# A change to a kernel

A Trainium2 kernel in raw Bass. Each change is traced through the code before it is run; then its result is given, and at the end why.

## The inputs

From the reference program:

~~~python
kernel_name = 'mk_conv_seq_d4_conv_nchw192_r4_7481a6'
~~~

The reference program's inputs, by name, type and shape:

~~~text
x: float32 [16, 48, 16, 16]
L0_conv_en_g: float32 [48]
L0_conv_en_b: float32 [48]
L0_conv_n1_g: float32 [6, 48]
L0_conv_n1_b: float32 [6, 48]
L0_conv_qkv_w: float32 [6, 144, 48]
L0_conv_qkv_b: float32 [6, 144]
L0_conv_proj_w: float32 [6, 48, 48]
L0_conv_proj_b: float32 [6, 48]
L0_conv_rpb: float32 [6, 225, 6]
L0_conv_n2_g: float32 [6, 48]
L0_conv_n2_b: float32 [6, 48]
L0_conv_fc1_w: float32 [6, 192, 48]
L0_conv_fc1_b: float32 [6, 192]
L0_conv_fc2_w: float32 [6, 48, 192]
L0_conv_fc2_b: float32 [6, 48]
L0_conv_fn_g: float32 [48]
L0_conv_fn_b: float32 [48]
L0_conv_conv_w: float32 [48, 48, 3, 3]
L1_conv_norm1_g: float32 [48]
L1_conv_norm1_b: float32 [48]
L1_conv_w_sed: float32 [16, 48, 48]
L1_conv_proj_w: float32 [48, 48]
L1_conv_proj_b: float32 [48]
L1_conv_norm2_g: float32 [48]
L1_conv_norm2_b: float32 [48]
L1_conv_fc1_w: float32 [48, 192]
L1_conv_fc1_b: float32 [192]
L1_conv_fc2_w: float32 [192, 48]
L1_conv_fc2_b: float32 [48]
L2_conv_w1: float32 [12, 48]
L2_conv_gamma: float32 [12]
L2_conv_beta: float32 [12]
L2_conv_running_mean: float32 [12]
L2_conv_running_var: float32 [12]
L2_conv_w2: float32 [432, 12]
L2_conv_b2: float32 [432]
L2_conv_bias: float32 [48]
L3_conv_W_in: float32 [96, 48]
L3_conv_W_dw: float32 [96, 1, 3, 3]
L3_conv_b_dw: float32 [96]
L3_conv_W_xd: float32 [16, 96]
L3_conv_W_w: float32 [1152, 16]
L3_conv_W_l: float32 [384, 16]
L3_conv_W_u: float32 [384, 16]
L3_conv_W_d: float32 [384, 16]
L3_conv_w_m: float32 [4]
L3_conv_grn_gamma: float32 [96]
L3_conv_grn_beta: float32 [96]
L3_conv_ln_w: float32 [96]
L3_conv_ln_b: float32 [96]
L3_conv_W_out: float32 [48, 96]
~~~

## The kernel

This version passes the check below. Parts that the changes do not touch are left out, as marked.

~~~python
import numpy as np
from contextlib import ExitStack
import concourse.bass as bass
from concourse import mybir
from concourse.alu_op_type import AluOpType as ALU
F32 = mybir.dt.float32
BF16 = mybir.dt.bfloat16
ACT = mybir.ActivationFunctionType
AX = mybir.AxisListType
B, C, IMG = 16, 48, 16
HEADS, HD, BLOCKS, MLP = 6, 8, 6, 192
N = 64
CHUNK_B = 2
CHUNKS = B // CHUNK_B
EMBED = ((0, 1), (1, 4), (4, 8))
FIN_BANK, CONV_BANK, BACK_BANK = (0, 1, 2, 3, 2, 3, 2, 3), (0, 1, 4, 5), (6, 2, 7, 3)
SLOTS = BLOCKS * CHUNKS
TILES = 4
SC = HEADS * N
HP = HEADS // 2
VW = 2 * HD
VO = SC // HD + HEADS
PADW = IMG + 2
EPS, GATE_EPS = 1e-5, 1e-7
W_Q, W_K, W_V, W_1A, W_1B, W_PROJ, W_2B, W_2A, W_B2, W_GB = (int(n) for n in np.cumsum(
    [0, 120, 120, 96, 128, 128, 96, 96, 48, 48]))
W_COLS = W_GB + 4
WIN = 113
KA = C + 1
T_OFF = [0, 384, 1152, 1536, 2304, 2688]
T_COLS = 3456
L_OFF = [0, 384, 1920, 2304, 3840, 4224]
L_COLS = 5760
V_PROJ, V_PB, V_PCM, V_F1A, V_F1B, V_F2A, V_F2B, V_GA, V_GC, V_FB, V_YB = (int(n) for n in np.cumsum(
    [0, 192, 48, 256, 128, 128, 48, 112, 4, 2, 2]))
L1_COLS = V_YB + 2
DIN, G, HB = 96, 3, 3 * 512
LINE = 18 * 2
Q_XD, Q_OUT, Q_ONE, Q_IND, Q_BDW, Q_LN, Q_GRN, Q_WM, Q_MASK = (int(n) for n in np.cumsum(
    [0, 3 * 128, 6 * 112, 128, 4, 3, 6, 6, 4]))
L3_COLS = Q_MASK + 2
PIECES = ((0, 1024), (1024, HB))
U_W1, U_W2, U_BN, U_B2, U_BIAS = (int(n) for n in np.cumsum([0, 64, 4 * 112, 4, 4]))
L2_COLS = U_BIAS + 1
# ... lines 45 to 51 stand in the diff
PX_BANK = (4, 5, 6, 7, 6, 7, 6, 7)
Y_ADDED = [16 * (2 * u + 1 - u // 4) for u in range(7)]
class Step:
    pass
def build(nc, x_tok, wpack, rpb_raw, mask_in, ident_in, ident2_in, en_in, fn_in,
          conv_in, sed_in, sign_in, l1_in, l2_in,
          front_in, taps_in, gates_in, l3_in, spread_in, out):
    with ExitStack() as ctx:
        def sb(name, shape, dt=F32):
            return ctx.enter_context(nc.sbuf_tensor(name, shape, dt))
        l01_memory, l0_memory, l1_memory = (ctx.enter_context(ExitStack()) for _ in range(3))
        def l01(name, shape, dt=F32):
            return l01_memory.enter_context(nc.sbuf_tensor(name, shape, dt))
        def l1(name, shape, dt=F32):
            return l1_memory.enter_context(nc.sbuf_tensor(name, shape, dt))
        def l0(name, shape, dt=F32):
            return l0_memory.enter_context(nc.sbuf_tensor(name, shape, dt))
        def sem(name):
            return ctx.enter_context(nc.semaphore(name))
        def sems(name, n):
            return [sem(f"{name}{i}") for i in range(n)]
        def psum(name, banks):
            return ctx.enter_context(nc.psum_tensor(name, [128, banks, 512], F32))
        sc_bank, hid_bank = [psum("scores_a", 2), psum("scores_b", 2)], psum("wide", 2)
        y_bank, z_bank = psum("narrow", 1), psum("last", 1)
        ident = sb("ident", [128, 128])
        ident2 = sb("ident2", [128, 128], BF16)
        minus = sb("minus", [128, 128], BF16)
        a2 = sb("a2", [64 + C, 8, PADW, PADW])
        front_w = sb("front_w", [64 + C, DIN])
        taps_w = sb("taps_w", [64 + C, 6, DIN])
        gates_w = sb("gates_w", [128, 6 * 4 * DIN], BF16)
        l3w = sb("l3w", [128, L3_COLS])
        spread = sb("spread", [16, 4, 128])
        l2w = sb("l2w", [128, L2_COLS])
        neg_half8 = sb("neg_half8", [128, 16])
        half8 = sb("half8", [128, 8])
        gate_eps = sb("gate_eps", [128, 1])
        sed_w = l01("sed_w", [128, 6 * 768])
        rpb_sb = sed_w[0:N, 0:T_COLS]
        ypad = l01("ypad", [64 + C, B, PADW, PADW])
        conv_w = l01("conv_w", [64 + C, 6, 64])
        signs = l01("signs", [128, 288])
        l1w = l01("l1w", [128, L1_COLS])
        en_gb = l0("en_gb", [128, 2, C])
        fn_gb = l0("fn_gb", [120, 5])
        neg_half = l0("neg_half", [128, 16])
        perms = l0("perms", [128, 2, 128])
        wts = l0("wts", [128, BLOCKS, W_COLS])
        wmean = l0("wmean", [128, 6])
        bias_hm = l0("bias_hm", [128, T_COLS], BF16)
        bias_lm = l0("bias_lm", [128, L_COLS], BF16)
        x_all = l0("x_all", [128, CHUNKS, TILES, C])
        sqe = l0("sqe", [128, 16, C + 1])
        ste = l0("ste", [128, 4, CHUNKS * TILES])
        sqf, stf = l0("sqf", [128, TILES, C + 1]), l0("stf", [128, 2, TILES])
        zf = l0("zf", [128, 4, TILES, 64])
        st = []
        for s in range(2):
            t = Step()
            t.za, t.zb = l0(f"za{s}", [128, TILES, 64]), l0(f"zb{s}", [128, TILES, 64])
            t.sqa, t.sqb = l0(f"sqa{s}", [128, TILES, C + 1]), l0(f"sqb{s}", [128, TILES, C + 1])
            t.sta, t.stb = l0(f"sta{s}", [128, 2, TILES]), l0(f"stb{s}", [128, 2, TILES])
            t.xa, t.xb = l0(f"xa{s}", [128, 256]), l0(f"xb{s}", [128, 256])
            t.q = l0(f"q{s}", [120, 256])
            t.k = l0(f"k{s}", [120, 3, 256])
# ... lines 118 to 153 left out
        guess = sb("guess", [128, HB])
# ... lines 155 to 193 left out
        dve_step, sed_done, h_ready, proj1_done, fc1_done, g1_ready, fc2_done, yb_ready, y2_ready = (sem(n) for n in (
            "dve_step", "sed_done", "h_ready", "proj1_done", "fc1_done", "g1_ready", "fc2_done", "yb_ready", "y2_ready"))
# ... lines 196 to 204 left out
        y_added, recip_done, guess_ready, y_final = (sem(n) for n in (
            "y_added", "recip_done", "guess_ready", "y_final"))
# ... lines 207 to 270 left out
        def _(pool):
# ... lines 272 to 341 left out
            pool.memset(gate_eps[:], GATE_EPS).then_inc(late_set, 1)
# ... lines 343 to 413 left out
        def _(dve):
# ... lines 415 to 714 left out
                xc = chunk(xc1, e).rearrange("p t c -> p (t c)")
                step(dve.tensor_tensor(xc, B8[4 + e][:, 0:8 * C], xc, ALU.add))
            def second_normal(k):
                e = PAIR_ORDER[k]
                dve.wait_ge(rstd_ready, 4 + k + 1)
                dve.tensor_tensor(chunk(z2, e)[:, :, 0:C], chunk(xc1, e), b8(st1[:, e, 3]), ALU.mult).then_inc(norm_ready, 1)
            def take_map(e):
                dve.wait_ge(conv_done, e + 1)
                dve.tensor_copy(y2[:, 2 * e:2 * e + 2, :].rearrange("p b k -> p (b k)"), B8[CONV_BANK[e]][:]).then_inc(dve_maps, 1)
            take_map(1)
            for e in range(2):
                first_norm(e)
                first_normal(e)
            w = l1w[:, V_PROJ:V_PCM].rearrange("p (g c) -> p g c", c=C)
            step(dve.tensor_reduce(pmean[:], w, AX.X, ALU.add))
            dve.scalar_tensor_tensor(w, pmean[:].unsqueeze(2).to_broadcast([128, 5, C]), -1.0 / C, w, ALU.mult, ALU.add).then_inc(pb_ready, 1)
            dve.wait_ge(pb_ready, 1)
            step(dve.tensor_scalar(minus[:], ident[:], -1.0, None, ALU.mult))
            step(dve.tensor_tensor(taps_w[:], taps_w[:], front_w[:].unsqueeze(1).to_broadcast([64 + C, 6, DIN]), ALU.mult))
            take_map(3)
            for e in (2, 3):
                first_norm(e)
            for e in (2, 3):
                first_normal(e)
            dve.wait_ge(ld_gates, 16)
            for g in (4, 5):
                cols = graw[:, g * 4 * DIN:(g + 1) * 4 * DIN].rearrange("p (d c) -> p d c", d=4)
                step(dve.tensor_tensor(cols, cols, l3w[:, Q_WM:Q_WM + 4].unsqueeze(2).to_broadcast([128, 4, DIN]), ALU.mult))
            step(dve.tensor_copy(gpart[0][:], graw[:]))
            step(dve.scalar_tensor_tensor(graw[:], gpart[0][:], l3w[:, Q_MASK:Q_MASK + 1], graw[:], ALU.mult, ALU.add))
            step(dve.tensor_copy(gpart[1][:], graw[:]))
            step(dve.scalar_tensor_tensor(gates_w[:], gpart[1][:], l3w[:, Q_MASK + 1:Q_MASK + 2], graw[:], ALU.mult, ALU.add))
            add_projected(0)
            variance_1(0)
            for e in PAIR_ORDER[1:]:
                add_projected(e)
            second_normal(0)
            for k in (1, 2, 3):
                variance_1(PAIR_ORDER[k])
                if k > 1:
                    second_normal(k - 1)
            second_normal(3)
            def second_maps(k):
                e = PAIR_ORDER[k]
                dve.wait_ge(y2_ready, e + 1)
                dve.wait_ge(fc2_done, k + 1)
                step(dve.tensor_tensor(x2_pair(e), B8[e][0:64 + C, :].rearrange("p (i y x) -> p i y x", i=4, x=4),
                                       y2[0:64 + C, 2 * e:2 * e + 2, :].rearrange("p b (y x i) -> p i (b y) x", x=4, i=4), ALU.add))
                dve.tensor_reduce(pooled[:, 2 * e:2 * e + 2], x2[:, 2 * e:2 * e + 2, :, 1:1 + IMG], AX.XY, ALU.add).then_inc(pooled_ready, 1)
            def tap_weights(k):
                e = PAIR_ORDER[k]
                dve.wait_ge(wt_done, k + 1)
                dve.tensor_tensor(wt2[:, :, 2 * e:2 * e + 2], B8[POOL_BANK[k]][0:112, 8:16].rearrange("p (t b) -> p t b", t=4),
                                  l2w[0:112, U_B2:U_B2 + 4].unsqueeze(2).to_broadcast([112, 4, 2]), ALU.add).then_inc(wt_ready, 1)
            def row_taps(k):
                j0 = 2 * PAIR_ORDER[k]
                dve.wait_ge(wt_ready, k + 1)
                for tap in range(3):
                    for j in (j0, j0 + 1):
                        if tap:
                            dve.wait_ge(a_ready, 6 * k + 2 * tap - 1 + j - j0)
                        else:
                            dve.wait_ge(a_begun, 2 * k + j - j0 + 1)
                        dve.scalar_tensor_tensor(a2[:, j, 2:17, 1:17], x2[:, j, 0:15, tap:tap + 16], wt2[:, tap, j:j + 1],
                                                 a2[:, j, 2:17, 1:17], ALU.mult, ALU.add).then_inc(a_ready, 1)
            dve.wait_ge(late_set, 5)
            second_maps(0)
# ... lines 782 to 789 stand in the diff
            tap_weights(3)
            row_taps(2)
            row_taps(3)
            dve.wait_ge(a_ready, 24)
            def middle_px(c):
                dve.wait_ge(px_rest, c + 1)
                dve.tensor_copy(xb[32:64, c, :], B8[PX_BANK[c]][32:64, :]).then_inc(xb_mid, 1)
            def first_magnitudes():
                for g in range(G):
                    cols = slice(512 * g, 512 * (g + 1))
                    for k in (1, 2):
                        dve.wait_ge(first_abs, 2 * g + k)
                        dve.tensor_copy(gate[0][:, k, cols], B8[k][:]).then_inc(first_copied, 1)
                    for k in (1, 2):
                        if k == 2:
                            dve.wait_ge(first_added, 2 * g + 1)
                        dve.tensor_tensor(gsum[0][:, cols], gsum[0][:, cols], mag[k - 1][:, cols], ALU.add).then_inc(first_added, 1)
            def by_step(ap):
                return ap.rearrange("p (x k) -> p x k", x=16)
            def seen(hb, d, g):
                v = by_step((x3, x3t)[d % 2][:, hb, 512 * g:512 * (g + 1)])
                return v[:, ::-1] if d > 1 else v
            def states(g):
                return hst[:, :, g, 2:LINE - 2]
            def neighbours(x):
                row = hst[:, x, :, 0:32]
                return bass.AP(row.tensor, row.offset, [row.ap[0], [2, 3], [LINE, G], [1, 32]])
            def at_step(ap, x):
                return ap.rearrange("p (g x k) -> p g x k", g=G, x=16)[:, :, x]
            def unit(u):
                hb, d = u // 4, u % 4
                if u == 0:
                    first_magnitudes()
                sums = gsum[u % 2]
                for i in range(6):
                    g = i // 2
                    if i == 1 and d and u > 1:
                        dve.wait_ge(y_added, (Y_ADDED[u - 1] if d > 1 else Y_ADDED[u - 2]) - 16)
                    dve.wait_ge(lud_done, 9 * u + i + 1)
# ... lines 829 to 837 stand in the diff
                    dve.wait_ge(late_set, 10)
                for s in range(1, 8):
                    if s > 1:
                        dve.wait_ge(dve_step, chain[0] - 1)
                    for n in range(2):
                        if s > 1 and n:
                            dve.wait_ge(dve_step, chain[0] - 1)
                        x = 8 * n + s
                        gates = gate[u % 2][:].rearrange("p k (g x q) -> p k g x q", g=G, x=16)[:, :, :, x]
                        dve.tensor_tensor(prod[:, n], gates, neighbours(x - 1), ALU.mult).then_inc(dve_step, 1)
                        chain[0] += 1
                    for k in range(4):
                        for n in range(2):
                            dve.wait_ge(dve_step, chain[0] - 1)
                            x = 8 * n + s
                            t0, h = prod[:, n, 0], hst[:, x, :, 2:LINE - 2]
                            if k < 2:
                                op = dve.tensor_tensor(t0, t0, prod[:, n, 1 + k], ALU.add)
                            elif k == 2:
                                op = dve.tensor_tensor(t0, t0, at_step(sums[:], x), ALU.mult)
                            else:
                                op = dve.tensor_tensor(h, h, t0, ALU.subtract)
                            op.then_inc(dve_step, 1)
                            chain[0] += 1
                dve.wait_ge(dve_step, chain[0])
                if u:
                    dve.wait_ge(y_added, Y_ADDED[u - 1])
                for g in range(G):
                    dve.wait_ge(lud_done, 9 * u + 6 + g + 1)
                    dve.tensor_tensor(by_step(yo[:, 512 * g:512 * (g + 1)]), by_step(B8[3 + g][:]), states(g), ALU.mult).then_inc(lud_taken, 1)
                if u < 7:
                    dve.wait_ge(lud_taken, 9 * u + 9)
                else:
                    dve.wait_ge(y_added, Y_ADDED[6] + 16)
                    for g in range(G):
                        cols = slice(512 * g, 512 * (g + 1))
                        dve.wait_ge(lud_taken, 9 * u + 7 + g)
                        dve.tensor_tensor(ysum[hb][:, cols], ysum[hb][:, cols], yo[:, cols], ALU.add).then_inc(y_final, 1)
            def tail(hb, stages):
                yc = ysum[hb]
                if 0 in stages:
                    dve.wait_ge(tail_pe[hb], M_MEAN + 1)
                    if hb:
                        dve.wait_ge(y_final, 3)
                    for g in range(G):
                        cols = slice(512 * g, 512 * (g + 1))
                        dve.scalar_tensor_tensor(yc[:, cols], B8[TAIL_BANK[hb]][:], -1.0 / DIN, yc[:, cols], ALU.mult, ALU.add).then_inc(tail_dve[hb], 1)
                if 1 in stages:
                    r, t = mag[hb][:, 0:512], mag[hb][:, 512:1024]
                    dve.wait_ge(tail_act[hb], A_GUESS + 1)
                    step(dve.scalar_tensor_tensor(t, B8[TAIL_BANK[hb] + 1][:], DIN * EPS, r, ALU.add, ALU.mult))
                    step(dve.scalar_tensor_tensor(t, t, -0.5 / DIN, r, ALU.mult, ALU.mult))
                    step(dve.scalar_tensor_tensor(t, t, 1.5, r, ALU.add, ALU.mult))
                    for g in range(G):
                        cols = slice(512 * g, 512 * (g + 1))
                        dve.tensor_tensor(yqs[hb][:, cols], t, yc[:, cols], ALU.mult).then_inc(tail_dve[hb], 1)
                if 2 in stages:
                    def per_group(k):
                        return gxs[hb][:, k, 0:6].rearrange("p (g b) -> p g b", b=2)
                    dve.wait_ge(tail_pe[hb], M_GM + 1)
                    step(dve.tensor_scalar(gxs[hb][:, 2, 0:2], B8[TAIL_BANK[hb] + 1][:, 0:2], 1.0 / DIN, 1e-6, ALU.mult, ALU.add))
                    step(dve.reciprocal(gxs[hb][:, 3, 0:2], gxs[hb][:, 2, 0:2]))
                    step(dve.tensor_tensor(per_group(4), per_group(1), gxs[hb][:, 3, 0:2].unsqueeze(1).to_broadcast([128, G, 2]), ALU.mult))
                    for k, col in ((2, 0), (5, G)):
                        op = dve.tensor_tensor(per_group(k), per_group(4), fold[:, col:col + G].unsqueeze(2).to_broadcast([128, G, 2]), ALU.mult)
                        chain[0] += 1
# ... lines 904 to 931 left out
        def _(act):
# ... lines 933 to 1073 left out
            def squeeze_act(k):
                e = PAIR_ORDER[k]
                act.wait_ge(t_done, k + 1)
                act.activation(t2[:, 2 * e:2 * e + 2], B8[POOL_BANK[k]][0:64, 0:2], ACT.Relu, scale=l2w[0:64, U_BN:U_BN + 1],
                               bias=l2w[0:64, U_BN + 1:U_BN + 2]).then_inc(t_ready, 1)
# ... lines 1079 to 1085 left out
            second_affine(1)
            gelu_late(0, (2,))
            act.wait_ge(bn_ready, 6)
            for k in range(1, 4):
                if k > 1:
                    squeeze_act(k - 2)
                gelu_late(k, (0, 1))
                if k < 3:
                    second_affine(k + 1)
                gelu_late(k, (2,))
                if k == 2:
                    act.wait_ge(late_set, 8)
                if k > 1:
                    first_tap(k - 2)
            act.preload_act_table_set("natural_log_exp_and_others")
            def take_gates(u, g):
                cols = slice(512 * g, 512 * (g + 1))
                for k in range(3):
                    act.wait_ge(gate_done[k], 3 * u + g + 1)
                    if u == 1 and k and g == 0:
                        act.wait_ge(first_added, 6)
                    if u > 1 and k and g % 2 == 0:
                        act.wait_ge(sum_ready[g // 2], 32 * (u - 1))
                    op = act.activation((gsum[u % 2], mag[0], mag[1])[k][:, cols], B8[k][:], ACT.Abs)
                    if u == 0 and k:
                        op.then_inc(first_abs, 1)
                    else:
                        act.activation(gate[u % 2][:, k, cols], B8[k][:], ACT.Copy).then_inc(gate_taken[k], 1)
            def first_guess(u):
                for h, (lo, hi) in enumerate(PIECES):
                    if u:
                        act.wait_ge(sum_ready[h], 32 * u)
                    else:
                        act.wait_ge(first_added, (4, 6)[h])
                    if u and h == 0:
                        act.wait_ge(recip_done, 2 * u)
                    act.activation(guess[:, lo:hi], gsum[u % 2][:, lo:hi], ACT.Ln, bias=gate_eps[:]).then_inc(guess_ready, 1)
                for h, (lo, hi) in enumerate(PIECES):
                    act.wait_ge(guess_ready, 4 * u + h + 1)
                    act.activation(guess[:, lo:hi], guess[:, lo:hi], ACT.Exp, scale=-1.0).then_inc(guess_ready, 1)
            def take_x3(m):
                hb, g = m // 3, m % 3
                act.wait_ge(x3_done, m + 1)
                cols = slice(512 * g, 512 * (g + 1))
                straight = x3[:, hb, cols].rearrange("p (x y b) -> p b y x", y=16, b=2)
                crossed = x3t[:, hb, cols].rearrange("p (y x b) -> p b y x", x=16, b=2)
                for dst in (straight, crossed):
                    act.activation(dst, B8[X3_BANK[m]][:].rearrange("p (b y x) -> p b y x", b=2, x=16), ACT.Identity,
                                   bias=l3w[:, Q_BDW + g:Q_BDW + g + 1]).then_inc(x3_ready, 1)
            def round_px(c):
                act.wait_ge(px_done, c + 1)
                act.activation(xb[:, c, :], B8[PX_BANK[c]][:], ACT.Copy).then_inc(px_hi, 1)
            def middle_px(c):
                act.wait_ge(px_rest, c + 1)
                act.activation(xb[32:64, c, :], B8[PX_BANK[c]][32:64, :], ACT.Copy).then_inc(xb_mid, 1)
            def low_px(c):
                act.wait_ge(px_last, c + 1)
                act.activation(xb[96:128, c, :], B8[PX_BANK[c]][96:128, :], ACT.Copy).then_inc(xb_low, 1)
            def split_px(cs):
                for take in (round_px, middle_px, low_px):
                    for c in cs:
                        take(c)
            act.preload_act_table_set("natural_log_exp_and_others")
            act.wait_ge(a_ready, 12)
            for shift in range(2):
                src = a2[0:C, 2 * PAIR_ORDER[1]:2 * PAIR_ORDER[1] + 2, shift:PADW, :]
# ... lines 1152 to 1163 stand in the diff
            for g in range(G):
                take_gates(0, g)
            first_guess(0)
            def tail(hb, stages):
                yc = ysum[hb]
                if 0 in stages:
                    for g in range(G):
                        cols = slice(512 * g, 512 * (g + 1))
                        act.wait_ge(tail_dve[hb], D_YC + g + 1)
                        act.activation(yqs[hb][:, cols], yc[:, cols], ACT.Square).then_inc(tail_act[hb], 1)
                if 1 in stages:
                    r = mag[hb][:, 0:512]
                    act.wait_ge(tail_pe[hb], M_VAR + 1)
                    act.activation(r, B8[TAIL_BANK[hb] + 1][:], ACT.Ln, scale=1.0 / DIN, bias=fold[:, 9:10]).then_inc(tail_act[hb], 1)
                    act.wait_ge(tail_act[hb], A_LN + 1)
                    act.activation(r, r, ACT.Exp, scale=-0.5).then_inc(tail_act[hb], 1)
                if 2 in stages:
                    for g in range(G):
                        cols = slice(512 * g, 512 * (g + 1))
                        act.wait_ge(tail_dve[hb], D_YN + g + 1)
                        for b in range(2):
                            j = 2 * g + b
                            act.activation(yc[:, 512 * g + 256 * b:512 * g + 256 * b + 256], yqs[hb][:, cols].rearrange("p (q b) -> p b q", b=2)[:, b],
                                           ACT.Square, scale=l3w[:, Q_LN + g:Q_LN + g + 1], bias=l3w[:, Q_LN + G + g:Q_LN + G + g + 1],
                                           accum_out=gxs[hb][:, 0, j:j + 1]).then_inc(tail_act[hb], 1)
                if 3 in stages:
                    act.wait_ge(tail_dve[hb], D_V2 + 6)
                    for q in range(2):
                        act.wait_ge(tail_pe[hb], M_OUT + q + 1)
                        act.activation(ob[hb][:, q], B8[TAIL_BANK[hb] + q][0:64 + C, :], ACT.Copy).then_inc(tail_act[hb], 1)
            for u in range(1, 8):
                if u == 4:
                    split_px((6, 7))
                if u >= 2:
                    act.wait_ge(lud_taken, 9 * (u - 2) + 7)
                for g in range(G):
                    take_gates(u, g)
                if u == 1:
                    take_x3(3)
                    take_x3(4)
                if u == 2:
                    take_x3(5)
                if u == 3:
                    split_px((4, 5))
                first_guess(u)
            for stage in range(4):
                tail(0, (stage,))
                tail(1, (stage,))
        @block.tensor
        def _(pe):
            def windows_T(n):
                if not live(n):
                    return
                t = st[n % 2]
                pe.wait_ge(z1_ready, n + 1)
                if n >= 2:
                    pe.wait_ge(v_ready, n - 1)
                elif n == 1:
                    pe.wait_ge(xa_ready, 1)
                cols = y_ps[:, 0:256].rearrange("p (v b k) -> p b v k", v=2, b=2)
                for b in range(2):
                    z = t.za[:, 2 * b:2 * b + 2, :].rearrange("p u c -> p (u c)")
                    if shifted(n):
                        op = pe.transpose(cols[:, b], z, perms[:, 0])
                    else:
                        op = pe.transpose(cols[:, b].rearrange("p v (y i) -> p y v i", y=2), z, ident[:])
                op.then_inc(pe_wT, 1)
# ... lines 1231 to 1476 left out
                    op = pe.matmul(B8[m // 2][:, 256 * (m % 2):256 * (m % 2) + 256], sed_w[:, first:first + 128], xs[:, a, :],
                                   start=(a == 0), stop=(a == 5))
                if m % 2:
                    op.then_inc(sed_done, 1)
            pe.wait_ge(h_ready, 6)
            for e in range(4):
                dst = B8[4 + e][:, 0:8 * C].rearrange("p (i h c) -> p i h c", h=2, c=C)
                for h in range(2):
                    for j in range(2):
                        op = pe.matmul(dst[:, 2 * j:2 * j + 2, h], hs[:, j, tokens_of(e, h)], l1w[0:96, V_PROJ + 96 * j:V_PROJ + 96 * j + 96],
                                       start=True, stop=True)
                op.then_inc(proj1_done, 1)
            for e in range(4):
                for i in range(4):
                    for h in range(2):
                        pe.matmul(B8[e][64 * h:64 * h + 64, 128 * i:128 * i + 128], l1w[0:96, V_PCM + 64 * i:V_PCM + 64 * i + 64],
                                  hs[:, i // 2, tokens_of(e, h)], start=(i == 0), stop=False, skip_group_check=True)
            def second_T(k):
                e = PAIR_ORDER[k]
                pe.wait_ge(norm_ready, 4 + k + 1)
                if k:
                    pe.wait_ge(xs_ready, 8 + k)
                for i in range(4):
                    pair = z2[:, 8 * e + 2 * i:8 * e + 2 * i + 2, :].rearrange("p h k -> p (h k)")
                    op = pe.transpose(B8[4][0:112, 128 * i:128 * i + 128], pair[:, 0:112], ident[:])
                op.then_inc(zT_done, 1)
            def fc1_late(k, us):
                pe.wait_ge(xs_ready, 8 + k + 1)
                for u in us:
                    if k:
                        pe.wait_ge(g1_ready, 3 * (k - 1) + u + 1)
                    rows, col = ((slice(0, C), V_F1A), (slice(64, 64 + C), V_F1A), (slice(0, 64 + C), V_F1B))[u]
                    pe.matmul(B8[5 + u][:], l1w[rows, col:col + 128], xs2[rows, PAIR_ORDER[k], :], start=True, stop=True).then_inc(fc1_done, 1)
            def fc2_images(k):
                for h in range(2):
                    pe.wait_ge(g1_ready, 3 * k + h + 1)
                    pe.matmul(B8[PAIR_ORDER[k]][64 * h:64 * h + C, :], l1w[:, V_F2A:V_F2A + C], g1[:, k % 2, h, :], start=False, stop=False,
                              skip_group_check=True)
            def fc2_rest(k):
                pe.wait_ge(g1_ready, 3 * k + 3)
                pe.matmul(B8[PAIR_ORDER[k]][0:64 + C, :], l1w[:, V_F2B:V_F2B + 64 + C], g1[:, k % 2, 2, :], start=False, stop=True,
                          skip_group_check=True).then_inc(fc2_done, 1)
            def squeeze(k):
                e = PAIR_ORDER[k]
                pe.wait_ge(pooled_ready, k + 1)
                pe.matmul(B8[POOL_BANK[k]][0:64, 0:2], l2w[0:112, U_W1:U_W1 + 64], pooled[:, 2 * e:2 * e + 2], start=True, stop=True).then_inc(t_done, 1)
            def excite(k):
                e = PAIR_ORDER[k]
                pe.wait_ge(t_ready, k + 1)
                for tap in range(4):
                    op = pe.matmul(B8[POOL_BANK[k]][0:112, 8 + 2 * tap:10 + 2 * tap], l2w[0:64, U_W2 + 112 * tap:U_W2 + 112 * (tap + 1)],
                                   t2[:, 2 * e:2 * e + 2], start=True, stop=True)
                op.then_inc(wt_done, 1)
            second_T(0)
            fc1_late(0, (0, 1, 2))
            second_T(1)
            for k in range(4):
                fc2_images(k)
                if 0 < k < 3:
                    squeeze(k - 1)
                if k < 3:
                    fc1_late(k + 1, (0, 1))
                fc2_rest(k)
                if k < 3:
                    fc1_late(k + 1, (2,))
                if 0 < k < 3:
                    excite(k - 1)
# ... lines 1544 to 1550 stand in the diff
                for i in range(4):
                    op = pe.matmul(B8[bk][32 * i:32 * i + 32, :], gw[:, q, u % 4, cols], xb[:, 4 * hb + i, :], start=True, stop=True)
                op.then_inc(done, 1)
            def gates(u, groups=range(G)):
                for g in groups:
                    if u % 4 == 0 and g == 0:
                        pe.wait_ge(xb_mid, u + 4)
                        pe.wait_ge(xb_low, u + 4)
                    for k in range(3):
                        n = 3 * u + g
                        if k == 0 and n:
                            pe.wait_ge(gate_taken[0], n)
                        if k and 0 < n < 4:
                            pe.wait_ge(first_copied, 2 * n - 2 + k)
                        if k and n > 3:
                            pe.wait_ge(gate_taken[k], n - 3)
                        gate_mm(u, g, k, k, gate_done[k])
            pe.wait_ge(ld_late, 16 * 7)
            def conv3(*ms):
                for m in ms:
                    hb = m // 3
                    for h in range(2):
                        pe.wait_ge(maps_copied[h], 4 * hb + 4)
                    if m in (3, 4):
                        pe.wait_ge(xb_low, m)
                    if m == 5:
                        pe.wait_ge(x3_ready, 8)
                for part in range(2):
                    for kx in range(3):
                        for order in (ms, ) if part else [(m,) for m in ms]:
                            for i in range(4):
                                for m in order:
                                    hb, g = m // 3, m % 3
                                    j = 4 * (i % 2) + 2 * hb
                                    if part == 0:
                                        rows, ky, tap = slice(0, 64 + C), 0, kx
                                    elif m == ms[0]:
                                        rows, ky, tap = slice(0, C), 2, 3 + kx
                                    else:
                                        rows, ky, tap = slice(64, 64 + C), 1, 3 + kx
                                    op = pe.matmul(B8[X3_BANK[m]][32 * i:32 * i + 32, :], taps_w[rows, tap, 32 * g:32 * g + 32],
                                                   a3[i // 2][rows, j:j + 2, ky:ky + 16, kx:kx + 16],
                                                   start=(kx == 0 and part == 0), stop=(kx == 2 and part == 1))
                                    if part and kx == 2 and i == 3:
                                        op.then_inc(x3_done, 1)
            def project_px(cs):
                for c in cs:
                    if c < 4:
                        pe.wait_ge(x3_ready, 6)
                    elif c < 6:
                        pe.wait_ge(x3_ready, 12)
                    else:
                        pe.wait_ge(xb_low, c - 1)
                for g in range(G):
                    for c in cs:
                        rows = slice(32 * (c % 4), 32 * (c % 4) + 32)
                        op = pe.matmul(B8[PX_BANK[c]][:], l3w[rows, Q_XD + 128 * g:Q_XD + 128 * (g + 1)],
                                       x3[rows, c // 4, 512 * g:512 * (g + 1)], start=(g == 0), stop=(g == G - 1))
                        if g == G - 1:
                            op.then_inc(px_done, 1)
            def remainders_px(cs):
                for c in cs:
                    pe.wait_ge(px_hi, c + 1)
                    pe.matmul(B8[PX_BANK[c]][:], minus[:], xb[:, c, :], start=False, stop=True, skip_group_check=True).then_inc(px_rest, 1)
                for c in cs:
                    pe.wait_ge(xb_mid, c + 1)
                    pe.matmul(B8[PX_BANK[c]][96:128, :], minus[32:64, 32:64], xb[32:64, c, :], start=False, stop=True,
                              skip_group_check=True).then_inc(px_last, 1)
            def lud(u, i, g, q):
                n = 9 * u + i
                if n >= 3:
                    pe.wait_ge(lud_taken, n - 2)
                gate_mm(u, g, q, 3 + i % 3, lud_done)
            def in_gates(u):
                for i in range(6):
                    lud(u, i, i // 2, (3, 5)[i % 2])
            def out_gates(u):
                for g in range(G):
                    lud(u, 6 + g, g, 4)
            def tail(hb, stages):
                ones = l3w[:, Q_ONE:Q_ONE + 128]
                if 0 in stages:
                    if hb == 0:
                        pe.wait_ge(y_added, Y_ADDED[3])
                    else:
                        for k in range(2):
                            pe.wait_ge(gate_taken[k], (24, 21, 21)[k])
                    for g in range(G):
                        if hb:
                            pe.wait_ge(y_final, g + 1)
                        op = pe.matmul(B8[TAIL_BANK[hb]][:], ones, ysum[hb][:, 512 * g:512 * (g + 1)], start=(g == 0), stop=(g == G - 1))
                    op.then_inc(tail_pe[hb], 1)
                if 1 in stages:
                    for g in range(G):
                        pe.wait_ge(tail_act[hb], A_YQ + g + 1)
                        op = pe.matmul(B8[TAIL_BANK[hb] + 1][:], ones, yqs[hb][:, 512 * g:512 * (g + 1)], start=(g == 0), stop=(g == G - 1))
                    op.then_inc(tail_pe[hb], 1)
                if 2 in stages:
                    pe.wait_ge(tail_pool[hb], 1)
                    for g in range(G):
                        op = pe.matmul(B8[TAIL_BANK[hb] + 1][:, 0:2], ones, gxs[hb][:, 1, 2 * g:2 * g + 2], start=(g == 0), stop=(g == G - 1))
                    op.then_inc(tail_pe[hb], 1)
                if 3 in stages:
                    for q in range(2):
                        for g in range(G):
                            pe.wait_ge(tail_dve[hb], D_V2 + 2 * g + 2)
                            col = Q_OUT + 112 * (2 * g + q)
                            op = pe.matmul(B8[TAIL_BANK[hb] + q][0:112, :], l3w[:, col:col + 112], ysum[hb][:, 512 * g:512 * (g + 1)],
                                           start=(g == 0), stop=(g == G - 1))
# ... lines 1660 to 1667 stand in the diff
            for u in range(8):
                in_gates(u)
                if u == 0:
                    gates(1, (0,))
                if u < 7 and u != 3:
                    gates(u + 1, (1, 2))
                if u == 0:
                    conv3(3, 4)
                if u == 1:
                    conv3(5)
                if u == 3:
                    remainders_px((6, 7))
                    gates(4)
                out_gates(u)
                if u == 2:
                    project_px((4, 5))
                    remainders_px((4, 5))
                    project_px((6, 7))
                elif u < 6:
                    gates(u + 2, (0,))
            for stage in range(4):
                tail(0, (stage,))
                tail(1, (stage,))
def rel_pos_index():
    ws = 8
    coords = np.stack(np.meshgrid(np.arange(ws), np.arange(ws), indexing="ij")).reshape(2, -1)
    rel = (coords[:, :, None] - coords[:, None, :]).transpose(1, 2, 0)
    rel[:, :, 0] += ws - 1
    rel[:, :, 1] += ws - 1
    rel[:, :, 0] *= 2 * ws - 1
    return rel.sum(-1)
def window_order(shifted, v):
    order = []
    for sy in range(2):
        for sx in range(2):
            y0, x0 = (1 - sy if shifted else sy), (1 - sx if shifted and v == 1 else sx)
            for iy in range(4):
                for ix in range(4):
                    order.append((4 * y0 + iy) * 8 + 4 * x0 + ix)
    return np.array(order)
def attn_mask(u, v):
    ids = np.zeros((8, 8))
    if u == 1:
        ids[4:, :] += 2
    if v == 1:
        ids[:, 4:] += 1
    ids = ids.reshape(-1)
    return np.where(ids[None, :] != ids[:, None], -100.0, 0.0)
def bias_layout(rpb):
    rpi = rel_pos_index()
    tables = []
    for blk in range(BLOCKS):
        per_v = []
        for v in range(1 + blk % 2):
            o = window_order(blk % 2 == 1, v)
            per_v.append(rpb[blk][rpi[o][:, o]].transpose(0, 2, 1).reshape(N, 2, 3, N))
        tables.append(np.stack(per_v, 2).reshape(N, -1))
    mask = np.zeros((N, 2, 2, 2, 3, N))
    for u in range(2):
        for v in range(2):
            o = window_order(True, v)
            mask[:, u, :, v] = attn_mask(u, v)[o][:, o][:, None, None, :]
    return np.concatenate(tables, 1), mask.reshape(N, 1536)
def pack_l0(qkv_w, qkv_b, proj_w, proj_b, n1_g, n1_b, n2_g, n2_b, fc1_w, fc1_b, fc2_w, fc2_b):
    wp = np.zeros((BLOCKS, 128, W_COLS), np.float32)
    for l in range(BLOCKS):
# ... lines 1734 to 1891 left out
~~~

## The check

Each version is built for the chip and then run in the instruction-level simulator with its race detector on. The run must end, and the outputs must be finite and agree with the reference within bounds. A version can fail by a data race, a semaphore race, a deadlock, NaN or inf, wrong values, a read of memory that it has not written, or a refusal by the build. The simulator fills memory that was never written with NaN and refuses most reads of bytes that still belong to an earlier tile.

## Change 1, to the kernel above

~~~diff
--- before.py
+++ after.py
@@ -45,7 +45,7 @@
 M_MEAN, M_VAR, M_GM, M_OUT, M_ALL = (int(n) for n in np.cumsum([0, 1, 1, 1, 2]))
 A_YQ, A_LN, A_GUESS, A_SUM, A_OUT = 0, 3, 4, 5, 11
 D_YC, D_YN, D_V2, D_ALL = (int(n) for n in np.cumsum([0, 3, 3, 6]))
-X3_BANK = (3, 6, 7, 6, 7, 6)
+X3_BANK = (5, 6, 7, 6, 7, 6)
 TAIL_BANK = (6, 0)
 PAIR_ORDER = (0, 2, 1, 3)
 POOL_BANK = (0, 2, 1, 0)
@@ -782,8 +782,8 @@
             second_maps(1)
             tap_weights(0)
             row_taps(0)
+            tap_weights(1)
             second_maps(2)
-            tap_weights(1)
             row_taps(1)
             second_maps(3)
             tap_weights(2)
@@ -829,9 +829,10 @@
                     dst = by_step((xd if d else ysum[hb])[:, 512 * g:512 * (g + 1)]) if i % 2 else states(g)
                     dve.tensor_tensor(dst, by_step(B8[3 + i % 3][:]), seen(hb, d, g), ALU.mult).then_inc(lud_taken, 1)
                 dve.wait_ge(guess_ready, 4 * u + 4)
-                dve.scalar_tensor_tensor(sums[:], sums[:], GATE_EPS, guess[:], ALU.add, ALU.mult).then_inc(recip_done, 1)
+                scanned, near = (v.rearrange("p (j k) -> p j k", k=256)[:, :, 32:256] for v in (sums[:], guess[:]))
+                dve.scalar_tensor_tensor(scanned, scanned, GATE_EPS, near, ALU.add, ALU.mult).then_inc(recip_done, 1)
                 dve.wait_ge(recip_done, 2 * u + 1)
-                dve.scalar_tensor_tensor(sums[:], sums[:], -2.0, guess[:], ALU.add, ALU.mult).then_inc(recip_done, 1)
+                dve.scalar_tensor_tensor(scanned, scanned, -2.0, near, ALU.add, ALU.mult).then_inc(recip_done, 1)
                 dve.wait_ge(recip_done, 2 * u + 2)
                 dve.wait_ge(lud_taken, 9 * u + 6)
                 if u == 0:
@@ -1152,12 +1153,12 @@
                 dst = a3[0][64 * shift:64 * shift + C, 2 * PAIR_ORDER[1]:2 * PAIR_ORDER[1] + 2, 0:PADW - shift, :]
                 act.activation(dst.rearrange("p b y x -> p b (y x)"), src.rearrange("p b y x -> p b (y x)"), ACT.Copy).then_inc(maps_copied[0], 1)
             squeeze_act(2)
-            squeeze_act(3)
             take_x3(0)
             take_x3(1)
             first_tap(2)
+            squeeze_act(3)
+            take_x3(2)
             first_tap(3)
-            take_x3(2)
             for take in (round_px, low_px):
                 for c in range(4):
                     take(c)
@@ -1544,7 +1545,6 @@
                 if k < 2:
                     second_T(k + 2)
             squeeze(2)
-            squeeze(3)
             gw = gates_w[:].rearrange("p (g d c) -> p g d c", g=6, d=4)
             def gate_mm(u, g, q, bk, done):
                 hb, cols = u // 4, slice(32 * g, 32 * g + 32)
@@ -1660,8 +1660,9 @@
                         op.then_inc(tail_pe[hb], 1)
             conv3(0, 1)
             excite(2)
+            squeeze(3)
+            conv3(2)
             excite(3)
-            conv3(2)
             project_px(range(4))
             remainders_px(range(4))
             gates(0)
~~~

### Trace

1. Hunks.
- `X3_BANK[0]` goes 3 to 5: `conv3` m=0 writes and `take_x3(0)` reads bank 5.
- DVE: `tap_weights(1)` precedes `second_maps(2)`; `wt_done`, `wt_ready`, bank 2.
- DVE: the two refinement ops cover columns 32:256 of each 256 block of `sums` and `guess`; `recip_done`.
- ACT: `squeeze_act(3)` moves behind `first_tap(2)`; `take_x3(2)` precedes `first_tap(3)`.
- PE: `squeeze(3)` leaves its place after `squeeze(2)`.
- PE: the order becomes `conv3(0, 1)`, `excite(2)`, `squeeze(3)`, `conv3(2)`, `excite(3)`.

2. Bank 5, earlier users. The last writer is `fc1_late(3, (0, 1))` at u=0, `B8[5 + u]`. Is its reader finished before `conv3(0, 1)`? `fc2_images(3)` waits `g1_ready >= 3*3+0+1 = 10` and 11, and `fc2_rest(3)` waits 12; both precede `conv3` on PE. `gelu_late` is left out; by the wait `g1_ready, 3 * (k - 1) + u + 1` in `fc1_late`, that count is the one that frees bank 5+u. Closed by the wait for 12.

3. Bank 5, later users. `PX_BANK[1] = 5`; `project_px(range(4))` waits `x3_ready >= 6` for c<4. `take_x3` adds 2 per call, with the call order 0, 1, 2 unchanged, so 6 covers m=0. `lud` i=2 reaches bank 5 later, after `remainders_px`, as before.

4. Why bank 3 had to be given up. `PAIR_ORDER[3] = 3`, so `second_maps(3)` reads `B8[3]` and then raises `pooled_ready` to 4. `squeeze(3)` waits `pooled_ready >= 4`. It used to precede `conv3(0, 1)`; now it follows, and `conv3(0, 1)` touches only banks 5 and 6. The next printed write to bank 3 is `lud` i=0, far behind `squeeze(3)`.

5. The wait lost with the move. `conv3(0, 1)` no longer follows `pooled_ready >= 4`. It keeps `maps_copied[h] >= 4` for its `a3` reads. Bank 6 was last written by `fc1_late` u=1 and is covered by `g1_ready >= 11`. `taps_w` is scaled on DVE before `second_maps(0)`, and `squeeze(2)` still waits `pooled_ready >= 3`. The fourth pooled pair feeds only hb=1 maps, which `conv3(3, 4)` guards with `maps_copied >= 8`.

6. `squeeze(3)` writes bank `POOL_BANK[3] = 0`, columns 0:2. Earlier readers are `squeeze_act(0)` and `tap_weights(0)`; the latter precedes `second_maps(3)` on DVE, so `pooled_ready >= 4` orders it as before. `excite(2)` uses bank 1. `t_done` still counts k=0,1,2,3 in order, and `wt_done` likewise. `excite(3)` waits `t_ready >= 4`, raised by `squeeze_act(3)` after its read of bank 0.

7. Cycle from the DVE swap? `tap_weights(1)` needs `wt_done >= 2`, from `excite(1)` in trip k=2. That needs `t_ready >= 2` from `squeeze_act(1)`, which needs `squeeze(1)` and `pooled_ready >= 2` from `second_maps(1)`, earlier on DVE. `excite(1)` sits after `fc2_rest(2)` and `fc1_late(3, (2,))`, which need `g1_ready >= 9`. ACT reaches `squeeze_act(1)` at k=3 after `first_tap(0)`, which feeds `a_begun`; `first_tap` is left out. Nothing printed there needs `pooled_ready >= 3`. `second_maps(2)` has e=1 and reads bank 1, which `squeeze(2)` overwrites only after `pooled_ready >= 3`.

8. Cycle between ACT and PE? PE order: `squeeze(2)`, `conv3(0, 1)`, `excite(2)`, `squeeze(3)`, `conv3(2)`, `excite(3)`. `squeeze_act(2)` needs `t_done` 3; `take_x3(0)`, `take_x3(1)` need `x3_done` 1, 2; `first_tap(2)` depends on weights from `excite(2)` through `tap_weights(2)`; `squeeze_act(3)` needs `t_done` 4; `take_x3(2)` needs `x3_done` 3, and `conv3(2)` precedes `excite(3)`; `first_tap(3)` depends on `excite(3)`. Each producer is reachable. On DVE `second_maps(3)` precedes `tap_weights(2)`, so `pooled_ready` 4 arrives without `excite(2)`. `tap_weights(3)` needs `squeeze_act(3)`, behind `first_tap(2)`, whose weights were written earlier. The ACT copy waits `a_ready >= 12`, from `row_taps(1)`, ahead of all this. No loop forms.

9. The narrowed refinement. HB = 1536 gives j=6, k=256, view [128, 6, 224] fp32, both inputs starting at partition 0. `at_step` maps (g, x, k) to column 512g + 32x + k. Skipped columns: j even, 512g+0..31, is x=0; j odd, 512g+256..287, is x=8. Does anything read those? `at_step(sums[:], x)` uses `x = 8 * n + s` with s in 1..7: x = 1..7 and 9..15, never 0 or 8. First trip x=1: columns 32..63; middle x=9: 288..319; last x=15, g=2: 1504..1535; all refined. The skipped columns are overwritten at u+2 by the `ACT.Abs` in `take_gates`. `recip_done` still gains 2 per unit, matching `recip_done, 2 * u` in `first_guess`.

10. Weighing. No step reaches a fault. The riskiest new access is the `conv3` m=0 write to bank 5, closed before by `g1_ready >= 12` in `fc2_rest(3)` and after by `x3_ready >= 6` in `project_px`. The residual risk is an unprinted access that relied on the earlier `squeeze(3)` wait. The version should pass.

Verdict before the run: it passes the check (chance of passing: 85 in 100).

### Result

The version passed the check. It also gave the right result on a Trainium2 chip.

## Why change 1 passed

A near version failed with a data race:

~~~text
PsumBankConflict: PSUM bank conflict (core 0): PE WRITE(scores_b) and the earlier DVE READ(scores_b) both use PSUM bank 3, partitions 0-31, and nothing orders them: the earlier instruction is DVE instruction #1284 and engine PE is only synchronized with DVE instructions through #1283.
Prior Instruction I-3555 : DVE TensorTensor wait:S[fc2_done]>=4 out=[dt.float32@x2_set+1729:[[2304, 112], [1, 4], [18, 32], [4, 4]]] in=[dt.float32@scores_b_set+512:[[1024, 112], [1, 512]], dt.float32@y2_set+1536:[[2048, 112], [1, 4], [4, 128]]] op=AluOpType.add  update:S[dve_step]++1
[cut]
~~~

From that version to this one:

~~~diff
--- before.py
+++ after.py
@@ -46,5 +46,5 @@
 A_YQ, A_LN, A_GUESS, A_SUM, A_OUT = 0, 3, 4, 5, 11
 D_YC, D_YN, D_V2, D_ALL = (int(n) for n in np.cumsum([0, 3, 3, 6]))
-X3_BANK = (3, 6, 7, 6, 7, 6)
+X3_BANK = (5, 6, 7, 6, 7, 6)
 TAIL_BANK = (6, 0)
 PAIR_ORDER = (0, 2, 1, 3)
~~~

Moving `squeeze(3)` behind `conv3(0, 1)` took away the only printed PE wait on `pooled_ready >= 4` ahead of that convolution. `second_maps(3)` has `e = PAIR_ORDER[3] = 3`: it waits `fc2_done >= 4`, reads `B8[e][0:64 + C, :]`, and raises `pooled_ready` to 4 in its `tensor_reduce`.

The near version kept `X3_BANK[0] = 3`, so the first m=0 matmul wrote partitions 0-31 of bank 3 unordered against that read. The message names that read: I-3555, a DVE add with `wait:S[fc2_done]>=4` over 112 partitions, instruction #1284, with PE synchronized only through #1283. The PE write is cut from the message; it is `conv3` m=0, since `X3_BANK[0]` is the sole difference, the `conv3` matmul is its only printed PE use, and at i=0 that matmul writes `[32 * i:32 * i + 32, :]`, partitions 0-31.

The rule comes from the Trainium skill page "PSUM — Partial Sum Buffer": two engines in one bank and quadrant at once raise a collision error and corrupt data, so a semaphore must separate them. The message agrees.

The line that keeps this version right is `X3_BANK = (5, 6, 7, 6, 7, 6)`. Bank 5 was last written by `fc1_late(3, (0, 1))`, and `fc2_images(3)` waits `g1_ready >= 10` before `conv3`; by the wait in `fc1_late`, that count frees bank 5. In the original kernel, `squeeze(3)` waiting `pooled_ready >= 4` before `conv3(0, 1)` protected bank 3.

The trace in hindsight. Step 4 decided it: it tied bank 3 to `second_maps(3)` and to the moved `squeeze(3)`, the conflict the near version shows. Steps 2 and 3 closed bank 5 on both sides, and step 9 showed that x = 0 and 8 are not read by `at_step`. Step 2 and the bank 6 check of step 5 rested on the left-out `gelu_late`; steps 7 and 8 rested on the left-out `first_tap`. The pass settles those doubts and the residual one of step 10 for the check; the right result on the chip is separate evidence.

To carry over. When a PE call is moved later in a raw Bass kernel, list the waits it carried and check every PSUM bank written by the matmuls that now run ahead of it against that bank's last reader on another engine.
